# A change to a kernel

A Trainium2 kernel in raw Bass. Each change is traced through the code before it is run; then its result is given, and at the end why.

## The inputs

The reference program's inputs, by name, type and shape:

~~~text
x: float32 [6250, 256]
src: int32 [200000]
dst: int32 [200000]
edge_attr_128: float32 [200000, 128]
L0_gnn_W_edge: float32 [128, 256]
L0_gnn_b_edge: float32 [256]
L0_gnn_W1: float32 [256, 256]
L0_gnn_b1: float32 [256]
L0_gnn_W2: float32 [256, 256]
L0_gnn_b2: float32 [256]
L0_gnn_eps: float32 []
L0_gnn_gamma: float32 [256]
L0_gnn_beta: float32 [256]
L1_gnn_W: float32 [4, 256, 64]
L1_gnn_att: float32 [4, 128]
~~~

## The kernel

This version passes the check below. Parts that the changes do not touch are left out, as marked.

~~~python
from contextlib import ExitStack
import concourse.bass as bass
from concourse import mybir
ALU = mybir.AluOpType
ACT = mybir.ActivationFunctionType
AX = mybir.AxisListType
F32 = mybir.dt.float32
BF16 = mybir.dt.bfloat16
I32 = mybir.dt.int32
P = 128
NODES = 6250
EDGES = 200000
D = 256
HALF = D // P
EDGE_D = 128
HEADS = 4
HEAD_D = D // HEADS
J = 8
GROUP = P * J
GROUPS = -(-EDGES // GROUP)
EPAD = GROUPS * GROUP
RING = 4
ROUNDS = GROUPS // RING
PAIRS = J // 2
WIN = 128
ROW = D + HEADS
CHUNK = 448
CHUNKS = -(-NODES // CHUNK)
NPAD = CHUNK * CHUNKS
TAIL = NODES - CHUNK * (CHUNKS - 1)
TILES = 4
SUB = CHUNK // TILES
STEPS = CHUNKS // 2
ACC_W = NPAD + WIN
LINE = EPAD // P
# ... lines 36 to 41 left out
FLOOR = -80.0
ES_LIMIT = 19.0
NEG_NEAR = -40.0
# ... lines 45 to 50 stand in the diff
            return ctx.enter_context(nc.sbuf_tensor(name, shape, dt))
        def sem(name):
            return ctx.enter_context(nc.semaphore(name))
        def dram(name, shape, dt=F32):
            return nc.dram_tensor(name, shape, dt).ap()
        z_tab = dram("z_tab", (NPAD, ROW))
        es_tab = dram("es_tab", (NPAD, HEADS))
        ed_tab = dram("ed_tab", (NPAD, HEADS))
        ed_parts = dram("ed_parts", (NPAD + WIN, PARTS * HEADS), BF16)
        score_tab = dram("score_tab", (GROUPS, P, J * HEADS))
# ... lines 61 to 67 stand in the diff
        onehot = sb("onehot", [P, 3, J, WIN])
        idx = sb("idx", [P, RING, J], I32)
        dst_off = sb("dst_off", [P, GROUPS, J])
# ... lines 71 to 74 left out
        hot_t = sb("hot_t", [P, GROUP], BF16)
        ed_win = sb("ed_win", [P, RING, PARTS * HEADS], BF16)
        score = sb("score", [P, 3, J * HEADS])
# ... lines 78 to 84 left out
        part = sb("part", [P, 1])
        ones_row = sb("ones_row", [1, P])
        plan = sb("plan", [1, 3, GROUPS], I32)
        agg_sb = sb("agg_sb", [WIN, ROW])
        expo = sb("expo", [P, RING, J * HEADS])
        iota_i = sb("iota_i", [P, WIN], I32)
        iota = sb("iota", [P, WIN])
# ... lines 92 to 98 stand in the diff
        ln_eps = sb("ln_eps", [P, 1])
        bn_eps = sb("bn_eps", [P, 1])
        stats = sb("stats", [P, HALF, CHUNKS, 6])
# ... lines 102 to 107 left out
        counts = sb("counts", [P, 1])
# ... lines 109 to 122 left out
        early = node_x[:, :, :].rearrange("p k n -> p (k n)")
        dst_raw = early[:, 12 * D:12 * D + GROUPS * J].bitcast(I32)
        firsts = early[:, 20 * D:20 * D + 2 * GROUPS].bitcast(I32).rearrange("p (a n) -> p a n", a=2)
# ... lines 126 to 131 stand in the diff
        ones_bf = onehot[:, 2, 2, 0:P // 2].bitcast(BF16)
        plan_f = early[0:1, 24 * D:24 * D + 3 * GROUPS].rearrange("p (a n) -> p a n", a=3)
        spare = rows[:, :, :, :].rearrange("p r j c -> p (r j c)")
        def halves(ap):
            return ap.rearrange("p (k n) -> p k n", k=HALF)
        def carve(room):
            used = [0]
            def take(*shape):
                size = 1
# ... lines 141 to 181 left out
        psum = ctx.enter_context(nc.psum_tensor("psum", [P, 8, 512], F32))
        banks = [psum[:, n, :] for n in range(8)]
        agg_ps, turn_ps = banks[4], banks[5]
        iota_turn = [banks[n][:, 512 - WIN:512] for n in (6, 7)]
        iota_ps, expo_ps = banks[1][:, 0:WIN], banks[1][:, WIN:WIN + J * HEADS]
# ... lines 187 to 191 left out
        passed = sem("passed")
# ... lines 193 to 195 left out
        class Layer:
            def __init__(self, n):
                s = lambda name: sem(f"{name}{n}")
                self.idx_in = [s(f"idx_in_{u}_") for u in range(RING)]
                self.rows_in = [s(f"rows_in_{u}_") for u in range(RING)]
                self.edge_in = [s(f"edge_in_{u}_") for u in range(RING)]
                self.edge_done, self.summed, self.msg_ready = s("edge_done"), s("summed"), s("msg_ready")
                self.onehot_ready, self.agg_ready, self.agg_copied = s("onehot"), s("agg"), s("aggc")
                self.turned, self.group_done = s("turned"), s("group_done")
                self.x_onehot, self.x_agg, self.x_copied = s("x_onehot"), s("x_agg"), s("x_copied")
                self.x_turned, self.x_added = s("x_turned"), s("x_added")
                self.acc_zero = s("acc_zero")
# ... lines 208 to 213 stand in the diff
        def two(name):
            return [sem(f"{name}{b}_") for b in range(2)]
# ... lines 216 to 218 left out
        l_in = [sem(f"l_in{n}_") for n in range(4)]
        l_zout, l_eout = (two(f"l_{x}") for x in ("zout", "eout"))
# ... lines 221 to 232 left out
        m_last, m_lastT, m_carry, m_carryT = (sem(f"m_{x}") for x in ("last", "lastT", "carry", "carryT"))
# ... lines 234 to 238 left out
        def rounds(eng, body, finish_nodes=None, ends=0, begun=False, peeled=0):
# ... lines 240 to 243 left out
            def end(n):
                return eng.value_load(node_ends[0:1, ends, bass.ds(n, 1)], min_val=0, max_val=ROUNDS - 1)
# ... lines 246 to 255 left out
            with eng.If(chunks > 0):
                with eng.Fori(0, chunks) as c:
                    lo, hi = end(c), end(c + 1)
# ... lines 259 to 261 left out
            lo = end(chunks)
# ... lines 263 to 265 left out
        def last_nodes(eng, finish_nodes, c0):
            with eng.If(c0 < CHUNKS - 1):
                with eng.Fori(c0, CHUNKS - 1) as c:
                    finish_nodes(c, GROUPS)
# ... lines 270 to 275 stand in the diff
            again = int(layer == 1 and not fast)
            def load_ends(i, u, g):
                of_padding = isinstance(g, int) and g == GROUPS
                base = 0 if of_padding else sp.value_load(plan[0:1, 0, bass.ds(g, 1)], min_val=0, max_val=NODES)
                if not (first_round(i) and g < 2):
                    sp.wait_ge(L.spread_hot, g - 1)
                    sp.sem_inc(passed, 1)
                sp.dma_start(dst_t[:, u % 2, :], t["dst_jp"][g].to_broadcast([P, GROUP])).then_inc(L.dst_in[u % 2], 16)
                if not first_round(i):
                    sp.wait_ge(L.edge_done, g - RING + 1)
                sp.sem_inc(passed, 1)
                sp.dma_start(ed_win[:, u, :], ed_parts[bass.ds(base, WIN), :]).then_inc(L.ed_in[u], 16)
            def load_nodes(c, done):
                sp.wait_ge(a_pe1, HALF * c)
                sp.sem_inc(passed, 1)
                sp.dma_start(x_in[0], t["x_t"][:, :, bass.ds(c * CHUNK, CHUNK)]).then_inc(a_in, 16)
# ... lines 292 to 298 stand in the diff
                if layer == 0:
                    sp.wait_ge(L.edge_done, PAIRS * (g - RING + 1))
# ... lines 301 to 317 stand in the diff
        def pass_gathers(pool, L, layer, begun=False):
            table, width = (t["x"], D) if layer == 0 else (z_tab, ROW)
            again = int(layer == 1 and not begun)
            def body(i, u, g):
                if not first_round(i):
                    pool.wait_ge(L.group_done, g - RING + 1)
                    pool.sem_inc(passed, 1)
# ... lines 325 to 331 stand in the diff
            for k in range(HALF):
                last = pe.transpose(turn_ps[:, k * WIN:(k + 1) * WIN], agg_sb[:, k * P:(k + 1) * P],
# ... lines 334 to 337 left out
            last.then_inc(dst_sem, 1)
# ... lines 339 to 361 left out
        def mlp_act(act, bank1, bank2):
            def finish_nodes(c, done):
# ... lines 364 to 369 left out
                for k in range(HALF):
                    ins = act.activation(node_x[:, k, bass.ds(c * CHUNK, CHUNK)], banks[bank2 + k][:, 0:CHUNK],
                                         ACT.Identity, bias=cols[:, 1, k:k + 1])
                ins.then_inc(a_act2, 1)
# ... lines 374 to 417 left out
        def finish_nodes_act(act, group_done):
            def finish_nodes(c, done):
                at = bass.ds(c * CHUNK, CHUNK)
# ... lines 421 to 429 left out
                for s in range(TILES):
                    ins = act.activation(out_c[0:SUB, s, :], out_c[0:SUB, s, :], ACT.Identity,
# ... lines 432 to 443 left out
        def finish_nodes_dve(dve):
            def finish_nodes(c, done):
                at = c if isinstance(c, int) else bass.ds(c, 1)
# ... lines 447 to 485 left out
        def pass_matmuls(pe, L, layer, fast=False):
            finish_nodes = finish_nodes_pe(pe) if layer == 1 else mlp_pe(pe, L.group_done)
            width = D if layer == 0 else ROW
            msgs = PAIRS if layer == 0 else 2
            def edge_products(i, u, g, pairs):
                for q in pairs:
# ... lines 492 to 499 left out
                    last.then_inc(L.edge_done, 1)
            def spread_ed(i, u, g):
                pe.wait_ge(L.spread_hot, g + 1)
                pe.wait_ge(L.ed_in[u % RING], 16 * (i + u // RING) + 16)
                for j in range(J):
# ... lines 505 to 519 stand in the diff
                    pe.wait_ge(L.group_done, g)
                turn(pe, L, L.turned)
            def extras(u, g):
# ... lines 523 to 530 left out
            def body(i, u, g):
                n = g if first_round(i) else RING
                if layer == 0:
                    edge_products(i, u, g, range(PAIRS - 1))
# ... lines 535 to 541 stand in the diff
                    turn_first(g - 1, n == 1)
                if fast and layer == 1:
                    spread_ed(i, u + 1, g + 1)
            if fast and layer == 1:
                spread_ed(0, 0, 0)
# ... lines 547 to 553 stand in the diff
            last_nodes(pe, finish_nodes, c0 if fast else 0)
        def pass_act(act, L, layer, fast=False):
            width = D if layer == 0 else ROW
            def copy_window(dst_sem):
                act.copy(agg_sb[:, 0:width], agg_ps[0:WIN, 0:width]).then_inc(dst_sem, 1)
            def copy_first(g, at_start):
                act.wait_ge(L.agg_ready, g + 1)
# ... lines 561 to 570 left out
            def body(i, u, g):
                start = first_round(i) and g == 0
                if layer == 0:
                    for q in range(PAIRS):
# ... lines 575 to 578 left out
                        act.activation(pair, pair, ACT.Relu).then_inc(L.msg_ready, 1)
                else:
                    if fast:
                        act.wait_ge(L.scored, g + 1)
# ... lines 583 to 597 stand in the diff
            if not fast:
                extras(GROUPS - 1)
            last_nodes(act, finish_nodes, c0 if fast else 0)
        def pass_vector(dve, L, layer, fast=False):
            window_base = dve.alloc_register(f"window_base{layer}{fast}")
            def score_edges(i, u, g):
                js = lambda ap: ap.rearrange("p (j h) -> p j h", j=J)
                parts = banks[0][:, 0:J * PARTS * HEADS].rearrange("p (j q h) -> p j h q", j=J, q=PARTS)
# ... lines 606 to 613 stand in the diff
                dve.drain()
                dve.tensor_scalar(score[:, 2, :], lrelu[:, 0, :], 0.0, NEG_NEAR, ALU.is_equal, ALU.mult)
                dve.tensor_tensor(score[:, 0, :], lrelu[:, 0, :], lrelu[:, 1, :], ALU.subtract)
                dve.drain()
                dve.tensor_tensor(expo[:, u, :], score[:, 0, :], score[:, 2, :], ALU.add).then_inc(L.scored, 1)
            def add_window(base):
                at = bass.ds(base, WIN)
# ... lines 621 to 626 left out
            def make_hot_t(i, u, g):
                dve.wait_ge(L.dst_in[u % 2], 32 * i + 16 * (u // 2) + 16)
                if not (isinstance(g, int) and g == 0):
                    dve.wait_ge(L.edge_done, g)
                for q in range(4):
                    part = slice(q * GROUP // 4, (q + 1) * GROUP // 4)
# ... lines 633 to 659 left out
            def make_onehot(hot, off, dst_sem):
                dve.tensor_tensor(onehot[:, hot, :, :], off.unsqueeze(2).to_broadcast([P, J, WIN]),
                                  iota[:, :].unsqueeze(1).to_broadcast([P, J, WIN]), ALU.is_equal).then_inc(dst_sem, 1)
# ... lines 663 to 666 left out
            def body(i, u, g):
# ... lines 668 to 671 left out
                if layer == 0:
                    dve.wait_ge(L.rows_in[u], 16 * J * (i + 1))
# ... lines 674 to 676 left out
                    def add_edges(q):
                        dve.wait_ge(L.edge_done, PAIRS * g + q + 1)
                        pair = rows[:, u, 2 * q:2 * q + 2, 0:D]
                        dve.tensor_tensor(pair, pair, banks[q][:, :].rearrange("p (j d) -> p j d", j=2),
                                          ALU.add).then_inc(L.summed, 1)
# ... lines 682 to 690 left out
                    add_edges(3)
                else:
                    if fast:
# ... lines 694 to 707 stand in the diff
                    finish((u - 1) % RING, g - 1)
            if fast and layer == 1:
                make_hot_t(0, 0, 0)
# ... lines 711 to 714 left out
        def single0_loads(sp):
            def load_nodes(c, at):
                sp.wait_ge(a_sum, c)
                sp.sem_inc(passed, 1)
                sp.dma_start(x_in[0], t["x_t"][:, :, bass.ds(c * CHUNK, CHUNK)]).then_inc(a_in, 16)
# ... lines 720 to 738 stand in the diff
                if b == 0:
                    pe.wait_ge(layer0.edge_in[u], 16 * i + 16)
                if not (first_round(i) and g == 0):
                    pe.wait_ge(added, 2 * g + b - 1)
                for q in range(2):
                    bank = banks[2 * b + q]
                    pe.matmul(bank[:, 0:2 * D], ones_bf[:, :], bias_rhs[:, :], start=True, stop=False)
                    for h in range(2):
                        j = 4 * b + 2 * q + h
# ... lines 748 to 761 stand in the diff
                pe.wait_ge(layer0.agg_copied, g + 1)
                if not early:
                    pe.wait_ge(layer0.group_done, g - 1)
# ... lines 765 to 768 left out
            def body(i, u, g):
                n = g if first_round(i) else GROUPS
# ... lines 771 to 780 stand in the diff
                for m in range(HALF):
                    for k in range(HALF):
                        last = pe.matmul(banks[2 + m][:, 0:CHUNK], w1[:, k, m * P:(m + 1) * P],
# ... lines 784 to 792 left out
            def finish_nodes(c, at):
                pe.wait_ge(added, 2 * at + 1)
                with pe.If(c > 0):
                    second_product(c - 1)
                pe.wait_ge(added, 2 * at + 2)
# ... lines 798 to 807 left out
            pe.wait_ge(added, 2 * GROUPS - 1)
            with pe.If(c0 > 0):
# ... lines 810 to 835 stand in the diff
                    act.activation(x_in[1][:, k, :], banks[2 + k][:, 0:CHUNK], ACT.Relu,
                                   bias=cols[:, 0, k:k + 1]).then_inc(a_act1, 1)
            before = act.alloc_register("chunk_before")
            def second_bias(c):
                act.wait_ge(a_pe2, c + 1)
                for k in range(HALF):
                    ins = act.activation(node_x[:, k, bass.ds(c * CHUNK, CHUNK)], banks[k][:, 0:CHUNK],
                                         ACT.Identity, bias=cols[:, 1, k:k + 1])
                ins.then_inc(a_act2, 1)
# ... lines 845 to 853 left out
            act.sem_inc(a_act2, 1)
            c0 = rounds(act, body, finish_nodes)
            with act.If(c0 > 0):
                act.reg_mov(before, c0 - 1)
                second_bias(act.snap(before, min_val=0, max_val=CHUNKS - 2))
            copy_window((GROUPS - 2) % RING, GROUPS - 2, 2 * GROUPS + 1)
            copy_window((GROUPS - 1) % RING, GROUPS - 1, 2 * GROUPS + 3)
            last_nodes(act, finish_last, c0)
        def single0_vector(dve):
            def step():
# ... lines 864 to 872 stand in the diff
                dve.tensor_tensor(onehot[:, u % 2, 0:n, :], here.unsqueeze(2).to_broadcast([P, n, WIN]),
                                  iota_turn[(u + 1) % 2].unsqueeze(1).to_broadcast([P, n, WIN]),
                                  ALU.is_equal).then_inc(layer0.onehot_ready, 1)
            def add_window(u, g, halves):
                base = dve.value_load(plan[0:1, 0, bass.ds(g, 1)], min_val=0, max_val=NODES)
                at = bass.ds(base, WIN)
                dve.wait_ge(half_done, halves)
                dve.tensor_tensor(acc[:, :, at], acc[:, :, at],
# ... lines 881 to 887 stand in the diff
                    add_window((u - 3) % RING, g - 3, 2 * g + 1)
                add_edges(i, u, g, 1)
            prev = dve.alloc_register("prev_chunk_single")
            def add_nodes(c):
                chunk = acc[:, :, bass.ds(c * CHUNK, CHUNK)]
                dve.wait_ge(a_in, 16 * c + 16)
                dve.scalar_tensor_tensor(chunk, x_in[0], eps1[:, 0:1], chunk, ALU.mult, ALU.add).then_inc(a_sum, 1)
# ... lines 895 to 898 left out
            def earlier_statistics(c, back):
                with dve.If(c > back - 1):
                    dve.wait_ge(a_act2, c + 2 - back)
                    dve.sem_inc(passed, 1)
# ... lines 903 to 924 left out
        def _(sp):
            for u in range(RING):
                sp.dma_start(idx[:, u, :], t["src_idx"][u]).then_inc(layer0.idx_in[u], 16)
            for out, of in ((wz[:, :, 0:D], t["wz"]), (att[:, 0, :], t["att_src"].to_broadcast([P, D])),
                            (att[:, 1, :], t["att_dst"].to_broadcast([P, D]))):
                sp.dma_start(out, of).then_inc(wz_in, 16)
            for out, of in ((b_edge[:, :], t["b_edge"].to_broadcast([P, D])), (w_edge[:, :], t["w_edge"]),
                            (eps1[:, :], t["eps"].to_broadcast([P, 1]))):
                sp.dma_start(out, of).then_inc(edge_w_in, 16)
            for out, of in ((firsts[:, 0, :], t["first"].to_broadcast([P, GROUPS])),
                            (firsts[:, 1, :], t["last"].to_broadcast([P, GROUPS])),
                            (dst_raw[:, :], t["dst_pm"])):
                sp.dma_start(out, of).then_inc(dst_in, 16)
            for u in range(RING):
                sp.dma_start(edge_in[:, u, :], t["edge_t"][u]).then_inc(layer0.edge_in[u], 16)
            for out, of in ((cols[:, 0, :], t["b1"]), (cols[:, 1, :], t["b2"]),
                            (cols[:, 2, :], t["gamma"]), (cols[:, 3, :], t["beta"]),
                            (w1[:, :, :], t["w1"]), (w2[:, :, :], t["w2"])):
                sp.dma_start(out, of).then_inc(const_in, 16)
            sp.wait_ge(ends_ready, 1)
# ... lines 945 to 950 stand in the diff
            sp.dma_start(ed_parts[NPAD:NPAD + WIN, :], zero_b[:, :]).then_inc(l_tail, 16)
            sp.wait_ge(a_pe1, HALF * CHUNKS)
            def load_x(c):
                if c >= 4:
                    sp.wait_ge(l_res, c - 3)
                sp.sem_inc(passed, 1)
                sp.dma_start(buf_x[c % 4], t["x_t"][:, :, nodes(c)]).then_inc(l_in[c % 4], 16)
            def table_rows(tab, c):
                return tab[nodes(c), :].rearrange("(s p) c -> p s c", s=TILES)
# ... lines 960 to 966 stand in the diff
                    load_x(c + 4)
                sp.wait_ge(l_zc, TILES * (c + 1))
                sp.sem_inc(passed, 1)
                sp.dma_start(table_rows(z_tab, c), z_sb[c % 2][0:SUB, :, 0:ROW]).then_inc(l_zout[c % 2], 16)
                sp.wait_ge(l_split, c + 1)
                sp.sem_inc(passed, 1)
# ... lines 973 to 975 left out
            for b in range(2):
                sp.wait_ge(l_zout[b], 16 * STEPS)
                sp.wait_ge(l_eout[b], 16 * STEPS)
# ... lines 979 to 981 left out
            with sp.If(bounded < 1):
                for u in range(RING):
                    sp.wait_ge(layer1.rows_in[u], 16 * J)
                for tab, lo in ((es_tab, 0), (ed_tab, HEADS)):
                    sp.dma_start(tab.rearrange("(s p) c -> p s c", p=SUB),
                                 score_all[0:SUB, :, lo:lo + HEADS]).then_inc(tabs_out, 16)
                sp.wait_ge(tabs_out, 32)
                with sp.Fori(0, GROUPS // 2) as i:
# ... lines 990 to 994 left out
                    for u in range(2):
                        g = i * 2 + u
                        sp.wait_ge(s_score, g + 1)
                        sp.dma_start(score_tab[g], expo[:, u, :]).then_inc(s_stored[u], 16)
                for u in range(2):
                    sp.wait_ge(s_stored[u], 16 * (GROUPS // 2))
                line = score_tab.rearrange("g p c -> (g p c)").rearrange("(q n) -> q n", q=P)
                sp.dma_start(acc_line(0), line).then_inc(m_in, 16)
# ... lines 1003 to 1012 left out
        def _(pool):
            nc.gpsimd.iota(iota_i[:, :], pattern=[[1, WIN]], base=0, channel_multiplier=0).then_inc(consts, 1)
# ... lines 1015 to 1020 left out
            for u in range(RING):
                pool.wait_ge(layer0.idx_in[u], 16)
# ... lines 1023 to 1032 left out
            for c in range(CHUNKS):
                at = slice(c * TILES, (c + 1) * TILES)
# ... lines 1035 to 1074 left out
        def _(pe):
# ... lines 1076 to 1091 left out
            def turn_nodes(c):
# ... lines 1093 to 1095 left out
                for s in range(TILES):
                    at = slice(c * CHUNK + s * SUB, c * CHUNK + (s + 1) * SUB)
# ... lines 1098 to 1101 left out
            def project(c):
                for s in range(TILES):
                    at = slice(c * CHUNK + s * SUB, c * CHUNK + (s + 1) * SUB)
# ... lines 1105 to 1135 left out
        def _(act):
# ... lines 1137 to 1147 left out
            def batch_norm(c):
                if c >= 2:
                    act.wait_ge(l_res, c - 1)
                for k in range(HALF):
                    ins = act.activation(buf_r[c % 2][:, k, :], node_x[:, k, nodes(c)], ACT.Relu,
# ... lines 1153 to 1185 left out
        def _(dve):
# ... lines 1187 to 1346 left out
            with dve.If(bounded < 1):
# ... lines 1348 to 1372 left out
                for n in range(2):
                    pen, data, way = ((pen_in, e, slice(None)), (pen_out, f, slice(None, None, -1)))[n]
                    end = (LINE - 1, 0)[n]
# ... lines 1376 to 1409 left out
            with dve.Else():
                dve.wait_ge(layer1.acc_zero, 1)
                for b in range(2):
                    dve.wait_ge(l_zout[b], 16 * STEPS)
                    dve.wait_ge(l_eout[b], 16 * STEPS)
# ... lines 1415 to 1418 left out
def kernel(x, src, dst, edge_attr_128, L0_gnn_W_edge, L0_gnn_b_edge, L0_gnn_W1, L0_gnn_b1, L0_gnn_W2, L0_gnn_b2,
# ... lines 1420 to 1425 left out
    src_p = np.concatenate([np.asarray(src), np.zeros(pad, np.int32)])
    dst_p = np.concatenate([np.asarray(dst), np.full(pad, NODES, np.int32)])
    edge_p = np.concatenate([edge, np.zeros((pad, EDGE_D), edge.dtype)])
    x_t = np.zeros((D, NPAD), x.dtype)
    x_t[:, :NODES] = x.T
    by_half = lambda w: np.ascontiguousarray(np.asarray(w).reshape(HALF, P, -1).transpose(1, 0, 2))
# ... lines 1432 to 1440 stand in the diff
        "dst_jp": np.concatenate([dst_p, np.full(GROUP, NODES, np.int32)]).reshape(GROUPS + 1, P, J)
                    .transpose(0, 2, 1).reshape(GROUPS + 1, 1, GROUP),
        "first": dst_p[::GROUP].reshape(1, GROUPS),
# ... lines 1444 to 1465 left out
~~~

## The check

Each version is built for the chip and then run in the instruction-level simulator with its race detector on. The run must end, and the outputs must be finite and agree with the reference within bounds. A version can fail by a data race, a semaphore race, a deadlock, NaN or inf, wrong values, a read of memory that it has not written, or a refusal by the build. The simulator fills memory that was never written with NaN and refuses most reads of bytes that still belong to an earlier tile. The race detector takes semaphore waits and drains, with what follows from them, as order. Queue order serves between TensorE's matmuls and transposes, except in the row-tile case below; on another engine it does not order a compute instruction's write after an earlier compute instruction's read, whatever the distance. It also counts as data races, when nothing orders them, two engines on one PSUM bank and 32-partition quadrant, reads included; two matmuls from different row tiles of one tiling mode into one bank and quadrant; and two Pool instructions in which different Q7 cores both read or both write the same 16 partitions, the cores being counted from each operand's start partition. A wait on an engine's compute instruction covers its earlier compute instructions. Most reads of SBUF or PSUM bytes last written under another tensor's name are refused, padding included.

## Change 1, to the kernel above

~~~diff
--- before.py
+++ after.py
@@ -45,6 +45,11 @@
 PARTS = 3
 LAG = 3
 WEIGHT_LOADS = 6
+FAR_AT = RING * J - 1
+FAR_LO = (0, 44, 88, P)
+FAR_MID = (24, 68, 108)
+FAR_OF = [[(FAR_LO[q], FAR_MID[q]) for q in range(3)], [(FAR_MID[q], FAR_LO[q + 1]) for q in range(3)]]
+FAR_N = [sum(hi - lo for lo, hi in of) for of in FAR_OF]
 def build(nc, t):
     with ExitStack() as ctx:
         def sb(name, shape, dt=F32):
@@ -61,7 +66,9 @@
         expo_tab = dram("expo_tab", (GROUPS, P, J * HEADS))
         acc = sb("acc", [P, HALF, ACC_W])
         node_x = sb("node_x", [P, HALF, NPAD])
-        rows = sb("rows", [P, RING, J, ROW])
+        tiles = sb("tiles", [P, RING * J + 1, ROW])
+        rows = tiles[:, 0:RING * J, :].rearrange("p (r j) c -> p r j c", r=RING)
+        far_at = [sb(f"far_at{n}", [1, FAR_N[n]], I32) for n in range(2)]
         edge_room = sb("edge_room", [P, ACC_W])
         edge_in = edge_room[:, 0:RING * GROUP].rearrange("p (r n) -> p r n", r=RING)
         den = edge_room[0:HEADS, :]
@@ -92,7 +99,6 @@
         ident = sb("ident", [P, P])
         mean_w = sb("mean_w", [P, P])
         b_edge = sb("b_edge", [P, D])
-        w1x = sb("w1x", [P, HALF, D])
         weights = sb("weights", [P, 5 * CHUNK])
         cols = sb("cols", [P, 4, HALF])
         eps1 = sb("eps1", [P, 1])
@@ -126,6 +132,7 @@
         is_before = early[:, 32 * D:32 * D + GROUPS]
         wz_tmp = early[:, 40 * D:44 * D].rearrange("p (m n) -> p m n", n=D)
         att = hot_t[:, :].bitcast(F32).rearrange("p (a n) -> p a n", a=2)
+        w1x = hot_t[:, :].bitcast(F32).rearrange("p (k n) -> p k n", k=HALF)
         bias_rest = early[:, 36 * D:38 * D].rearrange("p (a n) -> p a n", a=2)
         bias_part = early[:, 38 * D:39 * D].bitcast(BF16).rearrange("p (a n) -> p a n", a=2)
         bias_rhs = onehot[:, 2, 0:2, :].rearrange("p j n -> p (j n)").bitcast(BF16)
@@ -208,6 +215,8 @@
                 self.spread_hot, self.scored = s("spread_hot"), s("scored")
                 self.ed_in = [s(f"ed_in_{u}_") for u in range(RING)] if n else []
                 self.dst_in = [s(f"dst_in_{u}_") for u in range(2)] if n else []
+                self.far_in = [s(f"far_in_{q}_") for q in range(3)]
+                self.far_at_in = [s(f"far_at_in_{e}_") for e in range(2)]
         layer0, layer1 = Layer(0), Layer(1)
         half_done, added, bias_ready = sem("half_done"), sem("added"), sem("bias_ready")
         a_sum = sem("a_sum")
@@ -270,6 +279,54 @@
             finish_nodes(CHUNKS - 1, GROUPS)
         def filled(g):
             return -(-(EDGES - (GROUPS - 1) * GROUP) // J) if isinstance(g, int) and g == GROUPS - 1 else P
+        def gathered(u, i):
+            return 16 * (J - 1) * i + 16 if u == RING - 1 else 16 * J * i
+        def far_tile(m):
+            if isinstance(m, int):
+                return tiles[:, FAR_AT + m % 2, :]
+            return tiles[:, bass.ds(FAR_AT + m % 2, 1), :].rearrange("p a c -> p (a c)")
+        def far_wait(eng, L, m):
+            for q in range(3):
+                eng.wait_ge(L.far_in[q], 16 * (FAR_LO[q + 1] - FAR_LO[q]) * m + 16)
+        class FarRows:
+            def __init__(self, eng, L, layer):
+                self.eng, self.L, self.layer, self.e = eng, L, layer, int(eng is not nc.sync)
+                self.at = [eng.alloc_register(f"far_row{layer}_{n}") for n in range(24)]
+                self.stage(1)
+            def stage(self, m):
+                line = t["far_idx"][m:m + 1, :] if isinstance(m, int) else t["far_idx"][bass.ds(m, 1), :]
+                lo = FAR_N[0] * self.e
+                self.eng.dma_start(far_at[self.e][:, :], line[:, lo:lo + FAR_N[self.e]]).then_inc(
+                    self.L.far_at_in[self.e], 16)
+            def begin(self, m, q):
+                eng, L = self.eng, self.L
+                size = 16 * (FAR_LO[q + 1] - FAR_LO[q])
+                if q == 0:
+                    if self.layer == 0:
+                        eng.wait_ge(half_done, 8 * m - 5)
+                    else:
+                        eng.wait_ge(L.edge_done, 4 * m - 2)
+                    eng.sem_inc(passed, 1)
+                    eng.wait_ge(L.far_at_in[self.e], 16 * m)
+                    eng.sem_inc(passed, 1)
+                eng.wait_ge(L.far_in[q], size * m - size + 16)
+                eng.sem_inc(passed, 1)
+                counts = [hi - lo for lo, hi in FAR_OF[self.e]]
+                first = sum(counts[:q])
+                eng.load(self.at[0:counts[q]], far_at[self.e][0:1, first:first + counts[q]])
+                if q == 2:
+                    self.stage(m + 1)
+            def some(self, m, q, piece=0, of=1):
+                eng, (lo, hi) = self.eng, FAR_OF[self.e][q]
+                table, width = (t["x"], D) if self.layer == 0 else (z_tab, ROW)
+                out = far_tile(m)
+                for n in range((hi - lo) * piece // of, (hi - lo) * (piece + 1) // of):
+                    row = eng.snap(self.at[n], min_val=0, max_val=NODES - 1)
+                    eng.dma_start(out[lo + n:lo + n + 1, 0:width], table[bass.ds(row, 1), 0:width]).then_inc(
+                        self.L.far_in[q], 16)
+            def third(self, m, q):
+                self.begin(m, q)
+                self.some(m, q)
         def first_round(i):
             return isinstance(i, int) and i == 0
         def pass_loads(sp, L, layer, fast=False):
@@ -292,7 +349,9 @@
             def body(i, u, g):
                 if layer == 0 and first_round(i):
                     return
-                if not first_round(i):
+                if fast and not first_round(i):
+                    sp.wait_ge(L.rows_in[u], gathered(u, i))
+                elif not first_round(i):
                     sp.wait_ge(L.rows_in[u], 16 * J * (i + again))
                 if not (fast and first_round(i)):
                     sp.dma_start(idx[:, u, :], t["src_idx"][g]).then_inc(L.idx_in[u], 16)
@@ -301,17 +360,23 @@
                     sp.dma_start(edge_in[:, u, :], t["edge_t"][g]).then_inc(L.edge_in[u], 16)
                 elif fast:
                     load_ends(i, u, g)
+                    if u > 0 and not first_round(i):
+                        far.third(i, u - 1)
                 else:
                     if not first_round(i):
                         sp.wait_ge(L.group_done, g - RING + 1)
                     sp.dma_start(expo[:, u, :], expo_tab[g]).then_inc(L.edge_in[u], 16)
+            if fast:
+                far = FarRows(sp, L, 1)
+                for q in range(3):
+                    sp.sem_inc(L.far_in[q], 16)
             rounds(sp, body)
             if layer == 0:
                 last_nodes(sp, load_nodes, 0)
             if fast and layer == 1:
                 load_ends(ROUNDS, 0, GROUPS)
-        def gather(L, table, width, u, count=P):
-            for j in range(J):
+        def gather(L, table, width, u, count=P, far=False):
+            for j in range(J - 1 if far and u == RING - 1 else J):
                 nc.gpsimd.indirect_dma_start(
                     rows[0:count, u, j, 0:width], None, table,
                     bass.IndirectOffsetOnAxis(ap=idx[0:count, u, j:j + 1], axis=0)).then_inc(L.rows_in[u], 16)
@@ -325,7 +390,7 @@
                 pool.wait_ge(L.idx_in[u], 16 * (i + again) + 16)
                 if not first_round(i):
                     pool.sem_inc(passed, 1)
-                gather(L, table, width, u, filled(g))
+                gather(L, table, width, u, filled(g), far=layer == 1 and begun)
             rounds(pool, body, begun=begun, peeled=1)
         def turn(pe, L, dst_sem):
             pe.sem_inc(passed, 1)
@@ -505,15 +570,16 @@
                     last = pe.matmul(banks[0][:, j * PARTS * HEADS:(j + 1) * PARTS * HEADS],
                                      hot_t[:, j * P:(j + 1) * P], ed_win[:, u % RING, :], start=True, stop=True)
                 last.then_inc(L.edge_done, 1)
-            def sum_window(hot, u, dst_sem):
+            def sum_window(hot, u, dst_sem, i=0):
                 for j in range(J):
-                    last = pe.matmul(agg_ps[0:WIN, 0:width], onehot[:, hot, j, :], rows[:, u, j, 0:width],
+                    row = far_tile(i)[:, 0:width] if u == RING - 1 and j == J - 1 and fast else rows[:, u, j, 0:width]
+                    last = pe.matmul(agg_ps[0:WIN, 0:width], onehot[:, hot, j, :], row,
                                      start=(j == 0), stop=(j == J - 1))
                 last.then_inc(dst_sem, 1)
-            def sum_first(u, g):
+            def sum_first(i, u, g):
                 pe.wait_ge(L.onehot_ready, g + 1)
                 pe.wait_ge(L.msg_ready, msgs * (g + 1))
-                sum_window(u % 2, u, L.agg_ready)
+                sum_window(u % 2, u, L.agg_ready, i)
             def turn_first(g, at_start):
                 pe.wait_ge(L.agg_copied, g + 1)
                 if not at_start:
@@ -535,7 +601,7 @@
                 if n >= 2 and not fast:
                     extras((u - 2) % RING, g - 2)
                 if n >= 1:
-                    sum_first((u - 1) % RING, g - 1)
+                    sum_first(i if u >= 1 else i - 1, (u - 1) % RING, g - 1)
                 if layer == 0:
                     edge_products(i, u, g, range(PAIRS - 1, PAIRS))
                 if n >= 1:
@@ -547,7 +613,7 @@
             c0 = rounds(pe, body, finish_nodes if fast else None, ends=1)
             if not fast:
                 extras(RING - 2, GROUPS - 2)
-            sum_first(RING - 1, GROUPS - 1)
+            sum_first(ROUNDS - 1, RING - 1, GROUPS - 1)
             turn_first(GROUPS - 1, False)
             if not fast:
                 extras(RING - 1, GROUPS - 1)
@@ -583,15 +649,34 @@
                     else:
                         act.wait_ge(L.edge_in[u], 16 * i + 16)
                         act.wait_ge(L.rows_in[u], 16 * J * (i + 2))
-                    ins = act.activation(rows[:, u, :, D:ROW], expo[:, u, :].rearrange("p (j h) -> p j h", j=J),
-                                         ACT.Exp)
+                    apart = fast and u == RING - 1 and not first_round(i)
+                    e = expo[:, u, :].rearrange("p (j h) -> p j h", j=J)
+                    ins = act.activation(rows[:, u, 0:J - apart, D:ROW], e[:, 0:J - apart, :], ACT.Exp)
+                    if apart:
+                        act.activation(far_tile(i)[:, D:ROW], e[:, J - 1, :], ACT.Exp)
                     if fast:
                         ins = act.activation(expo_ps, expo[:, u, :], ACT.Exp)
                     ins.then_inc(L.summed, 1)
+                    q, m = (u + 1) % RING, i + 1 if u == RING - 1 else i
+                    own = fast and q < 3 and not (first_round(i) and u < RING - 1)
+                    if own and u < RING - 1:
+                        far.begin(m, q)
+                        far.some(m, q, 0, 2)
                     if not start:
                         copy_first(g - 1, first_round(i) and g == 1)
+                    if own and u < RING - 1:
+                        far.some(m, q, 1, 2)
+                    elif own and first_round(i):
+                        far.third(m, q)
+                    elif own:
+                        with act.If(i < ROUNDS - 1):
+                            far.third(m, q)
                 if not start and not fast:
                     extras(g - 1)
+            if fast:
+                far = FarRows(act, L, 1)
+                for b in range(2):
+                    act.wait_ge(l_zout[b], 16 * STEPS)
             finish_nodes = finish_nodes_act(act, L.group_done) if layer == 1 else mlp_act(act, 6, 6)
             c0 = rounds(act, body, finish_nodes if fast else None, ends=1)
             copy_first(GROUPS - 1, False)
@@ -606,8 +691,15 @@
                 dve.wait_ge(L.edge_done, g + 1)
                 dve.tensor_reduce(js(score[:, 2, :]), parts, AX.X, ALU.add)
                 dve.drain()
-                dve.wait_ge(L.rows_in[u], 16 * J * (i + 1))
-                dve.tensor_tensor(js(score[:, 0, :]), js(score[:, 2, :]), rows[:, u, :, D:ROW], ALU.add)
+                dve.wait_ge(L.rows_in[u], gathered(u, i + 1))
+                apart = u == RING - 1 and not first_round(i)
+                near = slice(0, J - apart)
+                dve.tensor_tensor(js(score[:, 0, :])[:, near, :], js(score[:, 2, :])[:, near, :],
+                                  rows[:, u, near, D:ROW], ALU.add)
+                if apart:
+                    far_wait(dve, L, i)
+                    dve.tensor_tensor(js(score[:, 0, :])[:, J - 1, :], js(score[:, 2, :])[:, J - 1, :],
+                                      far_tile(i)[:, D:ROW], ALU.add)
                 dve.tensor_scalar(score[:, 1, :], score[:, 2, :], es_top[:, 0:1], None, ALU.add)
                 dve.drain()
                 dve.scalar_tensor_tensor(lrelu[:, :, :], score[:, 0:2, :], SLOPE, score[:, 0:2, :], ALU.mult, ALU.max)
@@ -694,14 +786,19 @@
                         score_edges(i, u, g)
                     dve.wait_ge(L.summed, g + 1)
                     for q in range(2):
-                        js = slice(q * J // 2, (q + 1) * J // 2)
+                        apart = fast and q == 1 and u == RING - 1 and not first_round(i)
+                        js = slice(q * J // 2, (q + 1) * J // 2 - apart)
                         z = rows[:, u, js, 0:D].rearrange("p j (h f) -> p j h f", h=HEADS)
                         w = rows[:, u, js, D:ROW]
                         if fast:
-                            w = expo_ps[:, q * J * HEADS // 2:(q + 1) * J * HEADS // 2].rearrange(
-                                "p (j h) -> p j h", h=HEADS)
-                        dve.tensor_tensor(z, z, w.unsqueeze(3).to_broadcast([P, J // 2, HEADS, HEAD_D]),
-                                          ALU.mult).then_inc(L.msg_ready, 1)
+                            w = expo_ps.rearrange("p (j h) -> p j h", h=HEADS)[:, js, :]
+                        ins = dve.tensor_tensor(z, z, w.unsqueeze(3).to_broadcast([P, J // 2 - apart, HEADS, HEAD_D]),
+                                                ALU.mult)
+                        if apart:
+                            z = far_tile(i)[:, 0:D].rearrange("p (h f) -> p h f", h=HEADS)
+                            w = expo_ps[:, (J - 1) * HEADS:J * HEADS]
+                            ins = dve.tensor_tensor(z, z, w.unsqueeze(2).to_broadcast([P, HEADS, HEAD_D]), ALU.mult)
+                        ins.then_inc(L.msg_ready, 1)
                 if fast and layer == 1:
                     make_hot_t(i, u + 1, g + 1)
                 if not (first_round(i) and g == 0):
@@ -720,19 +817,26 @@
             def body(i, u, g):
                 if first_round(i):
                     return
-                sp.wait_ge(layer0.rows_in[u], 16 * J * i)
+                sp.wait_ge(layer0.rows_in[u], gathered(u, i))
                 sp.dma_start(idx[:, u, :], t["src_idx"][g]).then_inc(layer0.idx_in[u], 16)
                 sp.wait_ge(half_done, 2 * (g - RING) + 2)
                 sp.dma_start(edge_in[:, u, :], t["edge_t"][g]).then_inc(layer0.edge_in[u], 16)
+                if u > 0:
+                    far.third(i, u - 1)
+            far = FarRows(sp, layer0, 0)
+            for q in range(3):
+                sp.sem_inc(layer0.far_in[q], 16)
             c0 = rounds(sp, body, load_nodes)
             last_nodes(sp, load_nodes, c0)
+            for u in range(RING):
+                sp.wait_ge(layer0.rows_in[u], gathered(u, ROUNDS))
         def single0_gathers(pool):
             def body(i, u, g):
                 pool.wait_ge(half_done, 2 * (g - RING) + 5)
                 pool.sem_inc(passed, 1)
                 pool.wait_ge(layer0.idx_in[u], 16 * i + 16)
                 pool.sem_inc(passed, 1)
-                gather(layer0, t["x"], D, u, filled(g))
+                gather(layer0, t["x"], D, u, filled(g), far=True)
             rounds(pool, body, begun=True, peeled=1)
         def single0_matmuls(pe):
             def edge_products(i, u, g, b):
@@ -748,14 +852,15 @@
                         last = pe.matmul(bank[:, h * D:(h + 1) * D], edge_in[:, u, j * P:(j + 1) * P], w_edge[:, :],
                                          start=False, stop=(h == 1))
                 return last
-            def sum_half(u, g, b, early):
+            def sum_half(i, u, g, b, early):
                 if b == 0:
                     pe.wait_ge(layer0.onehot_ready, g + 1)
                     if not early:
                         pe.wait_ge(layer0.agg_copied, g - 1)
                 pe.wait_ge(layer0.msg_ready, 2 * g + b + 1)
                 for j in range(4 * b, 4 * b + 4):
-                    last = pe.matmul(banks[4 + u % 2][:, 0:D], onehot[:, u % 2, j, :], rows[:, u, j, 0:D],
+                    row = far_tile(i)[:, 0:D] if u == RING - 1 and j == J - 1 else rows[:, u, j, 0:D]
+                    last = pe.matmul(banks[4 + u % 2][:, 0:D], onehot[:, u % 2, j, :], row,
                                      start=(j == 0), stop=(j == J - 1))
                 return last
             def turn_window(u, g, early):
@@ -771,10 +876,10 @@
                 if n >= 3:
                     turn_window((u - 3) % RING, g - 3, n < 5)
                 if n >= 2:
-                    sum_half((u - 2) % RING, g - 2, 1, n < 4)
+                    sum_half(i if u >= 2 else i - 1, (u - 2) % RING, g - 2, 1, n < 4)
                 edge_products(i, u, g, 0).then_inc(half_done, 1)
                 if n >= 1:
-                    sum_half((u - 1) % RING, g - 1, 0, n < 3)
+                    sum_half(i if u >= 1 else i - 1, (u - 1) % RING, g - 1, 0, n < 3)
                 edge_products(i, u, g, 1).then_inc(half_done, 1)
             def first_product(c):
                 pe.wait_ge(a_sum, c + 1)
@@ -810,26 +915,48 @@
                 second_product(c0 - 1)
             u = lambda g: g % RING
             turn_window(u(GROUPS - 3), GROUPS - 3, False)
-            sum_half(u(GROUPS - 2), GROUPS - 2, 1, False).then_inc(half_done, 1)
-            sum_half(u(GROUPS - 1), GROUPS - 1, 0, False).then_inc(half_done, 1)
+            sum_half(ROUNDS - 1, u(GROUPS - 2), GROUPS - 2, 1, False).then_inc(half_done, 1)
+            sum_half(ROUNDS - 1, u(GROUPS - 1), GROUPS - 1, 0, False).then_inc(half_done, 1)
             turn_window(u(GROUPS - 2), GROUPS - 2, False)
-            sum_half(u(GROUPS - 1), GROUPS - 1, 1, False).then_inc(half_done, 1)
+            sum_half(ROUNDS - 1, u(GROUPS - 1), GROUPS - 1, 1, False).then_inc(half_done, 1)
             turn_window(u(GROUPS - 1), GROUPS - 1, False).then_inc(half_done, 1)
             pe.wait_ge(added, 2 * GROUPS)
             last_nodes(pe, finish_last, c0)
         def single0_act(act):
-            def relu(u, g, b):
+            def relu(i, u, g, b):
                 act.wait_ge(added, 2 * g + b + 1)
-                half = rows[:, u, 4 * b:4 * b + 4, 0:D]
-                act.activation(half, half, ACT.Relu).then_inc(layer0.msg_ready, 1)
+                apart = b == 1 and u == RING - 1 and not first_round(i)
+                half = rows[:, u, 4 * b:4 * b + 4 - apart, 0:D]
+                ins = act.activation(half, half, ACT.Relu)
+                if apart:
+                    one = far_tile(i)[:, 0:D]
+                    ins = act.activation(one, one, ACT.Relu)
+                ins.then_inc(layer0.msg_ready, 1)
             def copy_window(u, g, halves):
                 act.wait_ge(half_done, halves)
                 act.copy(agg_sb[:, 0:D], banks[4 + u % 2][:, 0:D]).then_inc(layer0.agg_copied, 1)
             def body(i, u, g):
-                relu(u, g, 0)
+                q, m = (u + 1) % RING, i + 1 if u == RING - 1 else i
+                own = q < 3 and not (first_round(i) and u < RING - 1)
+                inside = own and u < RING - 1
+                if inside:
+                    far.begin(m, q)
+                relu(i, u, g, 0)
+                if inside:
+                    far.some(m, q, 0, 3)
                 if not (first_round(i) and g < 2):
                     copy_window((u - 2) % RING, g - 2, 2 * g + 1)
-                relu(u, g, 1)
+                if inside:
+                    far.some(m, q, 1, 3)
+                relu(i, u, g, 1)
+                if inside:
+                    far.some(m, q, 2, 3)
+                elif own and first_round(i):
+                    far.third(m, q)
+                elif own:
+                    with act.If(i < ROUNDS - 1):
+                        far.third(m, q)
+            far = FarRows(act, layer0, 0)
             def first_relu(c):
                 for k in range(HALF):
                     act.wait_ge(a_pe1, 2 * c + k + 1)
@@ -864,9 +991,15 @@
                 dve.drain()
             def add_edges(i, u, g, b):
                 dve.wait_ge(half_done, 2 * g + b + 1)
-                half = rows[:, u, 4 * b:4 * b + 4, 0:D]
-                dve.tensor_tensor(half, half, psum[:, 2 * b:2 * b + 2, :].rearrange("p b (j d) -> p (b j) d", j=2),
-                                  ALU.add).then_inc(added, 1)
+                apart = b == 1 and u == RING - 1 and not first_round(i)
+                half = rows[:, u, 4 * b:4 * b + 4 - apart, 0:D]
+                edges = psum[:, 2 * b:2 * b + 2, :].rearrange("p b (j d) -> p (b j) d", j=2)
+                ins = dve.tensor_tensor(half, half, edges[:, 0:4 - apart, :], ALU.add)
+                if apart:
+                    far_wait(dve, layer0, i)
+                    one = far_tile(i)[:, 0:D]
+                    ins = dve.tensor_tensor(one, one, edges[:, 3, :], ALU.add)
+                ins.then_inc(added, 1)
             def make_onehot(u, g):
                 n = J
                 here = dst_off[:, bass.ds(g, 1), 0:n].rearrange("p g j -> p (g j)")
@@ -881,7 +1014,7 @@
                                   banks[6 + u % 2][:, 0:HALF * WIN].rearrange("p (k n) -> p k n", k=HALF), ALU.add)
                 dve.drain().then_inc(layer0.group_done, 1)
             def body(i, u, g):
-                dve.wait_ge(layer0.rows_in[u], 16 * J * (i + 1))
+                dve.wait_ge(layer0.rows_in[u], gathered(u, i + 1))
                 add_edges(i, u, g, 0)
                 make_onehot(u, g)
                 if not (first_round(i) and g < 3):
@@ -945,6 +1078,8 @@
             one_window = sp.value_load(single[0:1, 0:1], min_val=0, max_val=1)
             with sp.If(one_window < 1):
                 pass_loads(sp, layer0, 0)
+                for u in range(RING):
+                    sp.wait_ge(layer0.rows_in[u], 16 * J * ROUNDS)
             with sp.Else():
                 single0_loads(sp)
             sp.wait_ge(acc_zeroed, 1)
@@ -960,7 +1095,6 @@
             for c in range(4):
                 load_x(c)
             for u in range(RING):
-                sp.wait_ge(layer0.rows_in[u], 16 * J * ROUNDS)
                 sp.dma_start(idx[:, u, :], t["src_idx"][u]).then_inc(layer1.idx_in[u], 16)
             for c in range(CHUNKS):
                 if c + 4 < CHUNKS:
@@ -1432,9 +1566,11 @@
     by_col = lambda v: np.ascontiguousarray(np.asarray(v).reshape(HALF, P).T)
     att = np.asarray(L1_gnn_att)
     end = np.full(1, -1, np.int32)
+    far_src = np.concatenate([src_p.reshape(ROUNDS, RING, P, J)[:, RING - 1, :, J - 1], np.zeros((1, P), np.int32)])
     arrays = {
         "x": x,
         "src_idx": src_p.reshape(GROUPS, P, J),
+        "far_idx": np.concatenate([far_src[:, lo:hi] for of in FAR_OF for lo, hi in of], axis=1),
         "dst_idx": dst_p.reshape(GROUPS, P, J),
         "dst_pm": dst_p.reshape(GROUPS, P, J).transpose(1, 0, 2).reshape(P, GROUPS * J),
         "dst_ext": np.concatenate([end, dst_p, end]).reshape(1, EPAD + 2),
~~~

### Trace

1. The hunks, in order.
- Constants: FAR_AT = 31, thirds of 44, 44 and 40 partitions. SP takes 24+24+20 = 68 rows and ACT takes 20+20+20 = 60.
- `tiles` has 33 row tiles and `rows` views the first 32. `far_at[0]` is [1,68] I32 and `far_at[1]` is [1,60] I32.
- `w1x` moves onto `hot_t`, beside `att`.
- New semaphores per layer: three `far_in` and two `far_at_in`.
- `gathered`, `far_tile`, `far_wait` and `FarRows` are new.
- Fast layer 1 loads, gathers, matmuls, ACT and DVE split off j = 7 of u = 3. The single-window layer 0 does the same.
- The `rows_in` wait before the layer 1 `idx` loads moves into the two branches.
- The host adds `far_idx`.

2. Space and shapes. `w1x` gave back 2*256*4 = 2048 bytes. The extra tile takes 1040, and `far_at` takes 272 + 240, so the total is 1552. `hot_t` is 1024 bf16 = 2048 bytes, exactly [2,256] fp32. `w1x` and `att` share those bytes under one tensor name. The lines that write and read `w1x`, and the reads of `att`, are left out, so their order stays unproved. Semaphores grow by 10. Of those counted in `Layer`, 28 + 34 becomes 72.

3. Counts of `rows_in[3]`. Round 0 gathers 8 columns and later rounds gather 7. After i rounds the value is 16*8 + 16*7*(i-1) = 112i + 16, which is `gathered(3, i)`. For i = 1 it is 128, for i = 2 it is 240, and for i = 49 it is 5504. The removed wait of 16*8*49 returns as `gathered(u, ROUNDS)` in the single branch and as `16 * J * ROUNDS` in the other. Closed.

4. Which tile? `far_tile(0)` is tile 31 = `rows[:,3,7]`, filled by the Pool gather of round 0. m = 1 is tile 32, m = 2 is tile 31, and m = 48 is tile 31. PE at u = 0 sums group g-1 with `i - 1`, and the tail uses `ROUNDS - 1` = 48. The two-behind half uses i-1 for u < 2. All agree.

5. Can a far DMA land on a tile that PE still reads, in layer 0? The last reader for m is round m-2, g = 4m-5, second half. It is issued in body 4m-3 before `edge_products(i, u, g, 0).then_inc(half_done, 1)`, which is increment 2(4m-3)+1 = 8m-5. `eng.wait_ge(half_done, 8 * m - 5)` is that value. MATMULs complete in order, so it closes. Layer 1: the reader sits in body 4m-4, whose `spread_ed` raises `edge_done` to 4m-2, the value waited for. Closed.

6. `far_in` counts. The initial `sem_inc` gives 16, and each round adds 16 per row. Before issuing round m, both engines wait for size*(m-1)+16, the full total so far. One engine can add round m increments only after that total was met, so no wait is met by mixed increments. DVE waits for size*m+16, which needs every row. For third 0 at m = 48 this is 704*48+16 = 33808. The Trainium skill does not give a limit for that.

7. Does issue reach a cycle? ACT issues q = 0 at u = 3 of round m-1, then q = 1 and q = 2 at u = 0 and 1. SP issues at u = 1, 2, 3. DVE needs them at u = 3, g = 4m+3. ACT at g = 4i+3 waits for `half_done` 8i+3 after a relu that needed more. SP in layer 1 at u = 1 waits for `edge_done` 4i-2, equal to the `load_ends` wait of g-3. `act.If(i < ROUNDS - 1)` stops m = 49. No cycle.

8. Arithmetic splits. In layer 0, three pairs plus `edges[:, 3, :]` cover columns 4 to 7 of the half. ACT relu has the same split, and the increment sits on the last instruction. Layer 1: `near` is 0:7, then the far column. The exp is written to D:ROW of the far tile after `scored`. The `expo_ps` slices are 4:7 and column 7. VectorE takes at most one PSUM input each time. These are legal and complete. ACT reading `z_tab` waits `l_zout[b]` for 16*7, so the table rows have landed.

9. Padding. `far_idx` has 49 + 1 = 50 rows. `stage(m + 1)` at m = 48 reads row 49, inside the table. The last group's far rows come from `src_p`, padded with zeros, so all are valid indices.

10. The `far_at` buffer within a layer. `stage(1)` raises `far_at_in` to 16, and `begin(m, 0)` waits for 16*m. The loads of q = 0, 1, 2 follow, and `self.stage(m + 1)` refills after the last load. Stage m is therefore complete before stage m+1 is issued. The refill follows the register load on the same sequencer with no semaphore between them. Whether the load is synchronous for the detector is not printed; this is a second exposure.

11. The same buffer across layers. In single-window layer 0, SP reaches `far.third(48, 2)` and ACT reaches `far.begin(48, 2)`. Each issues `stage(49)`, a DMA write to `far_at[e]` raising `layer0.far_at_in[e]` to 16*49 = 784. Who waits for 784? The only wait on that semaphore is `eng.wait_ge(self.L.far_at_in[self.e], 16 * m)` with m at most 48, which is 768. The semaphore is new in the diff, so no left-out line can name it. The added tail of `single0_loads` waits for `rows_in` only.

12. Then fast layer 1 builds `FarRows(sp, L, 1)` and `FarRows(act, L, 1)`, whose constructor runs `self.stage(1)`. That is a DMA into the same `far_at[e]`, with `layer1.far_at_in[e]`. Does `l_zout` order it? It counts the z-table stores, not the DMA of step 11. Does the shared issuing queue order it? The Trainium skill's DMA page on two DMAs through the same engine says only the completion semaphore orders them. Writes of rows of 68 or 60 elements have no other chain to layer 1. So the two writes to `far_at` are unordered, and the later `eng.load` of round 1 is also unordered with the older write. Time between them is long, but the detector counts waits, not time.

13. Weighing. The ring, tile reuse and counts close. The cross-layer write after write on `far_at` is met on every schedule that takes the single-window path and then the fast path. Softer exposures are the refill after a register load (same class), the hidden order of `att` against `w1x`, and registers: 24 per layer on each of two engines. The forecast is a data race on `far_at` at the start of layer 1, unless the detector gives one issuing queue an order the skill denies.

Verdict before the run: it fails with a data race (chance of passing: 38 in 100).

### Result

The version failed with a semaphore race.

~~~text
SemaphoreRace: The program ends on core 0 but no engine of the core is ordered after these semaphore increments. Wait for each on core 0 before the program ends (a plain Pool drain also waits for Pool's own DMAs):
  semaphore $141 far_at_in_0_0: SP (I-2044) (incremented it to 784)
  semaphore $142 far_at_in_1_0: Activation (I-10491) (incremented it to 784)
  semaphore $180 far_at_in_0_1: SP (I-3494) (incremented it to 784)
  semaphore $181 far_at_in_1_1: Activation (I-13329) (incremented it to 784)
~~~

## Trying a fix

Step 11 of the trace found this fault: `self.stage(m + 1)` at m = 48 raises each `far_at_in` to 784, while no wait exceeds 768. SP ($141, $180) and Activation ($142, $181) each do so in both layers. Each issuer must wait for `16 * ROUNDS` before leaving its pass, which also closes step 12.

~~~diff
--- before.py
+++ after.py
@@ -325,4 +325,6 @@
                     eng.dma_start(out[lo + n:lo + n + 1, 0:width], table[bass.ds(row, 1), 0:width]).then_inc(
                         self.L.far_in[q], 16)
+            def finish(self):
+                self.eng.wait_ge(self.L.far_at_in[self.e], 16 * ROUNDS)
             def third(self, m, q):
                 self.begin(m, q)
@@ -376,4 +378,5 @@
             if fast and layer == 1:
                 load_ends(ROUNDS, 0, GROUPS)
+                far.finish()
         def gather(L, table, width, u, count=P, far=False):
             for j in range(J - 1 if far and u == RING - 1 else J):
@@ -683,4 +686,6 @@
             if not fast:
                 extras(GROUPS - 1)
+            if fast:
+                far.finish()
             last_nodes(act, finish_nodes, c0 if fast else 0)
         def pass_vector(dve, L, layer, fast=False):
@@ -829,4 +834,5 @@
             c0 = rounds(sp, body, load_nodes)
             last_nodes(sp, load_nodes, c0)
+            far.finish()
             for u in range(RING):
                 sp.wait_ge(layer0.rows_in[u], gathered(u, ROUNDS))
@@ -986,4 +992,5 @@
             copy_window((GROUPS - 2) % RING, GROUPS - 2, 2 * GROUPS + 1)
             copy_window((GROUPS - 1) % RING, GROUPS - 1, 2 * GROUPS + 3)
+            far.finish()
             last_nodes(act, finish_last, c0)
         def single0_vector(dve):
~~~

One constructor stage and 48 refills make 49, so 16 * 49 = 784 is reached exactly and no wait can hang. Each wait stands in the branch that issued the loads, and layer 1 restages only after it. No space or semaphore is added. The remaining risk is a data race, such as the refill after a register load or the order on `hot_t`. Chance of passing: 83 in 100.

The patched version passed the check.

The run confirms that waiting for 784 on the issuing engine satisfies the check; it was not made on a chip. The patch cures the fault and keeps the row split and the prefetch. "Each issuer must wait" is too strong: the message asks that some engine of the core be ordered after the increments, and leaving out `stage(49)` would remove them. That surplus load remains. The forecast's doubts about the refill and `hot_t` drew no objection.

## Why change 1 failed

The rule that decides comes from the message: some engine of the core must be ordered after the semaphore increment of every DMA before the program ends. Before the change there was no `far_at` and no prefetch into it, so these increments did not exist.

Harm on a chip is unclear. The Trainium skill's DMA page names the completion semaphore as the ordering between two DMAs, and no wait counts that of layer 0's last write. The same page says that an increment lands only after every earlier write from its SDMA engine, and `far_wait` counts row loads issued after `stage(49)`; where the two use the same SDMA engines, the write of `stage(49)` has landed when `far_wait` ends. That it could land over layer 1's `stage(1)` is therefore not shown.

The trace in hindsight. Step 11 had the right lines and numbers, but it treated them only as the start of a memory conflict and looked at layer 0 alone. Steps 12 and 13 then forecast a data race on `far_at` between layers. The message reports no such race; it names the increments themselves, two of them in layer 1, where no later `stage` exists to conflict with. Step 13's statement that the counts close is false for `far_at_in`.

The same arithmetic applied to layer 1, and the question of who waits before the end, would have shown it. Step 12's conflict is not confirmed by the run, and its "no other chain" left out the waits of `far_wait` on row loads issued later; `far.finish()` in layer 0 closes it in the patched version.

Step 10's refill after `eng.load` stands unchanged in the patched version, so the check does not object to it. In step 8, "three pairs" is wrong: the first add covers three columns, 4 to 6 of the group, and `edges[:, 3, :]` serves column 7.

To carry over. When a change adds a prefetch that runs one step ahead, compare the last increment of its semaphore with the largest wait, in every layer and on every engine. If a surplus DMA is kept, some engine must be ordered after its increment before the program ends, by a wait of its own or by other waits (for Pool's own DMAs a plain Pool drain also serves), even if nobody reads its data.
